# A change to a kernel

A Trainium2 kernel in raw Bass. Each change is traced through the code before it is run; then its result is given, and at the end why.

## The inputs

From the reference program:

~~~python
kernel_name = 'mk_flamingo_gated_d1_seqx_r8_78bc29'
~~~

The reference program's inputs, by name, type and shape:

~~~text
x: float32 [4, 512, 128]
ctx_768: float32 [4, 77, 96]
g_xattn: float32 [1]
g_ffn: float32 [1]
L0_xattn_Wq: float32 [128, 512]
L0_xattn_Wk: float32 [96, 512]
L0_xattn_Wv: float32 [96, 512]
L0_xattn_Wo: float32 [512, 128]
L0_xattn_bo: float32 [128]
L0_ffn_Wr: float32 [128, 8]
L0_ffn_W1: float32 [8, 128, 512]
L0_ffn_b1: float32 [8, 512]
L0_ffn_W2: float32 [8, 512, 128]
L0_ffn_b2: float32 [8, 128]
~~~

## The kernel

This version passes the check below. Parts that the changes do not touch are left out, as marked.

~~~python
from contextlib import ExitStack
import concourse.bass as bass
from concourse import mybir
F32 = mybir.dt.float32
BF16 = mybir.dt.bfloat16
I32 = mybir.dt.int32
ALU = mybir.AluOpType
ACT = mybir.ActivationFunctionType
AX = mybir.AxisListType.X
P = 128
EPS = 1e-5
def flamingo_block(nc, x, ctx_t, g_xattn, g_ffn, Wq_t, Wk_t, Wv_t, Wo, bo, Wr, W1b1, W2, b2, out):
    B, S, D = x.shape
    C, _, L = ctx_t.shape
    INNER = Wq_t.shape[0]
    DH = 64
    H = INNER // DH
    E, F, _ = W2.shape
    assert W1b1.shape == (E, P, F + F // P)
    T = B * S // P
    NPAIR = T // 2
    PAIRS_PER_BATCH = S // P // 2
    HC = INNER // P
    HPC = P // DH
    FC = F // P
    HL = H * L
    HALF = HL // 2
    NCH = -(-HL // P)
    LASTC = HL - (NCH - 1) * P
    BL = B * L
    SCALE = float(DH) ** -0.5
    NTOK = B * S
    REGION = NTOK
    NJ = T + E - 1
    ROW = D + 4
    MEAN, RSTD, GATE, TOKEN = D, D + 1, D + 2, D + 3
    NW = 6
    DROP = float(2 * NTOK)
# ... lines 39 to 42 left out
    scratch = nc.dram_tensor("expert_rows", [E * REGION, ROW], F32, kind="Internal").ap()
    with ExitStack() as es:
        def sb(name, shape, dt=F32):
            return es.enter_context(nc.sbuf_tensor(name, shape, dt))
        def sem(name):
            return es.enter_context(nc.semaphore(name))
# ... lines 49 to 54 left out
        vo = sb("vo", [C, H, D])
        A = sb("A", [P, B * HL])
        vwT = sb("vwT", [P, B, HL])
        vw = sb("vw", [P, B, NCH, D])
        wr_sb = sb("wr_sb", [P, E])
        w2_sb = sb("w2_sb", [P, E * FC * D])
        b2_bc = sb("b2_bc", [P, E * D])
        gates = sb("gates", [P, 2])
        tg = sb("tg", [P, 2])
# ... lines 64 to 88 left out
        rows = sb("rows", [P, T, ROW])
# ... lines 90 to 96 left out
        neg_lmax = sb("neg_lmax", [P, 2])
        below_max = sb("below_max", [P, 2, E])
        is_max = sb("is_max", [P, 2, E])
        first_max = sb("first_max", [P, 2])
        onehot = sb("onehot", [P, 2, E], BF16)
        running = sb("running", [P, T + 1, E], BF16)
        lexp = sb("lexp", [P, 2, E])
        lsum = sb("lsum", [P, 2])
        place = sb("place", [P, 2, E])
        place_i = sb("place_i", [P, 2], I32)
        payload = sb("payload", [P, 2, ROW])
        cnt = sb("cnt", [P, E])
        above = sb("above", [P, E, T])
        ntiles = sb("ntiles", [P, E])
        cum_in = sb("cum_in", [P, E])
        deltas = sb("deltas", [P, 3, E - 1])
        passed = sb("passed", [P, NJ, E - 1])
        picked = sb("picked", [P, 3, NJ, E - 1])
        pick = sb("pick", [P, 3, NJ])
        wanted = sb("wanted", [P, NJ])
# ... lines 117 to 137 left out
        BOUNDED = "the plan keeps every tile inside its expert's region and experts between 0 and E - 1"
        bank = es.enter_context(nc.psum_tensor("bank", [P, 8, 512], F32))
        PT0, PT1, ATT, MISC = 4, 5, 6, 7
        ctx_in, wq_in, wk_in, wv_in, wo_in = (sem(n) for n in ("ctx_in", "wq_in", "wk_in", "wv_in", "wo_in"))
        x_in = [sem(f"x_in{b}") for b in range(B)]
        gates_in, wr_in, bo_in, b2_in, w2_in = (sem(n) for n in ("gates_in", "wr_in", "bo_in", "b2_in", "w2_in"))
        pads_out, bias_row_in = sem("pads_out"), sem("bias_row_in")
        def sems(*names):
            return [sem(n) for n in names]
        def sem2(name):
            return [sem(f"{name}{s}") for s in range(2)]
        def semk(name):
            return [sem(f"{name}{k}") for k in range(NW)]
        memsets, consts, setup_ready, setup_act, setup_dve, tanh_ready, bo4_ready, b2_scaled = sems(
            "memsets", "consts", "setup_ready", "setup_act", "setup_dve", "tanh_ready", "bo4_ready", "b2_scaled")
# ... lines 153 to 164 left out
        rank_ready, rank_read = sems("rank_ready", "rank_read")
        payload_ready = sem2("payload_ready")
        scattered = sem2("scattered")
        cnt_ready, plan_step = sem("cnt_ready"), sem("plan_step")
        erows_in, w1_in = semk("erows_in"), semk("w1_in")
        exn_ready, exT_psum, exT_ready = semk("exn_ready"), semk("exT_psum"), semk("exT_ready")
        h_ready, hbias_ready, hid_ready = semk("h_ready"), semk("hbias_ready"), semk("hid_ready")
        y_ready, ybias_ready, eout_ready, stored = semk("y_ready"), semk("ybias_ready"), semk("eout_ready"), semk("stored")
        HPB = H // HPC
        k_side = [("qk", i, i, ("dve", "act")[i % 2]) for i in range(HPC)]
        k_side += [("A", h, (2 + h) % 8, ("dve", "act")[h % 2]) for h in range(H)]
        v_side = [("vo", i, 4 + i, "dve") for i in range(HPC)]
        v_side += [("vwT", h, (ATT, MISC)[h % 2], "dve") for h in range(H)]
        v_side += [("vw", b, (ATT, MISC, PT0, PT1)[b % 4], ("dve", "act")[b % 2]) for b in range(B)]
        v_side += [("vw_last", 0, ATT, "dve")]
        groups = k_side + v_side
        def emptied(eng, n):
            who = groups[n][3]
            count = sum(1 for g in groups[:n + 1] if g[3] == who)
            eng.wait_ge(setup_act if who == "act" else setup_dve, count)
        def group(what, index):
            return next(n for n, g in enumerate(groups) if g[:2] == (what, index))
        LATE = group("vwT", 5)
        def last_in_bank(b, before):
            return max((n for n, g in enumerate(groups[:before]) if g[2] == b), default=None)
        def empty(eng, src_bank, what, i):
            act = eng is nc.scalar
            def copy(dst, src, scale=None):
                if act:
                    return nc.scalar.activation(dst, src, ACT.Copy, scale=1.0 if scale is None else scale)
                if scale is None:
                    return nc.vector.tensor_copy(dst, src)
                return nc.vector.tensor_scalar(dst, src, scale, None, ALU.mult)
# ... lines 198 to 209 left out
        def fixed_wait(eng):
            eng.wait_ge(consts, 1)
        def one(t, lo=0, hi=D):
            return lambda tensor: tensor[:, bass.ds(t, 1), lo:hi].rearrange("p o d -> p (o d)")
        LOOP = (4, NPAIR - 2)
        def pairs(eng, pair):
            for j in range(LOOP[0]):
                pair(j)
            with eng.Fori(*LOOP) as j:
                pair(j)
            pair(NPAIR - 2)
            pair(NPAIR - 1)
        def runs(j, lag=0, ahead=0):
            return not isinstance(j, int) or (j >= lag and j + ahead < NPAIR)
        def normalise_x(dve, p, first=False):
            if not first:
                dve.wait_ge(xT_ready, p)
            for i in range(2):
                step = nc.vector.tensor_scalar(xn[:, i, :], one(2 * p + i)(x_sb), one(2 * p + i, 0, 1)(mv1),
                                               rstd1[:, bass.ds(2 * p + i, 1)], ALU.subtract, ALU.mult)
            step.then_inc(xn_ready, 1)
        def copy_xT(dve, p):
            dve.wait_ge(xT_ready, p + 1)
            nc.vector.tensor_copy(xnT[:, :, :].rearrange("p i k -> p (i k)"), bank[:, MISC, 0:2 * P]).then_inc(xnT_ready, 1)
        def head_max(dve, p, s):
            dve.wait_ge(scores_ready[s], p + 1)
            nc.vector.tensor_reduce(negmax[:, s, :].rearrange("p (b h) -> p b h", b=2),
                                    bank[:, 2 * s:2 * s + 2, 0:HALF].rearrange("p b (h l) -> p b h l", l=L),
                                    AX, ALU.max, negate=True).then_inc(max_ready[s], 1)
        def invert_sums(dve, p, s):
            dve.wait_ge(exp_ready[s], p + 1)
            nc.vector.reciprocal(rsum[:, s, :], expsum[:, s, :]).then_inc(rsum_ready[s], 1)
        def residual(dve, p, s):
            dve.wait_ge(attn_ready[s], p + 1)
            nc.vector.tensor_tensor(one(2 * p + s)(rows), bank[:, ATT, 0:D], one(2 * p + s)(x_sb), ALU.add)\
                .then_inc(resid_ready[s], 1)
        def residual_stats(dve, p, s):
            fixed_wait(dve)
            dve.wait_ge(resid_ready[s], p + 1)
            nc.vector.bn_stats(stats2[:, s, :], one(2 * p + s)(rows)).then_inc(stats2_ready[s], 1)
        def aggregate_x2(dve, r):
            for i in range(2):
                fixed_wait(dve)
                dve.wait_ge(stats2_ready[i], r + 1)
                step = nc.vector.bn_aggr(mv2[:, i, :], stats2[:, i, :])
            step.then_inc(mv2_ready, 1)
        def normalise_x2(dve, r):
            dve.wait_ge(rstd2_ready, r + 1)
            for i in range(2):
                step = nc.vector.tensor_scalar(xn2[:, i, :], one(2 * r + i)(rows), mv2[:, i, 0:1], mv2[:, i, 1:2],
                                               ALU.subtract, ALU.mult)
            step.then_inc(xn2_ready, 1)
            nc.vector.tensor_copy(rows[:, bass.ds(2 * r, 2), MEAN:RSTD + 1], mv2[:, :, :]).then_inc(stats_in_rows, 1)
        def copy_x2T(dve, r):
            dve.wait_ge(x2T_ready, r + 1)
            nc.vector.tensor_copy(xn2T[:, :, :].rearrange("p i k -> p (i k)"), bank[:, MISC, 0:2 * P]).then_inc(xn2T_ready, 1)
        def by_expert(v):
            return v.unsqueeze(1).to_broadcast([P, 2, E])
        def by_token(v):
            return v.unsqueeze(2).to_broadcast([P, 2, E])
        def router_logits():
            return bank[:, MISC, 0:2 * E].rearrange("p (i e) -> p i e", i=2)
        def max_logit(dve, r):
            dve.wait_ge(logits_ready, r + 1)
            nc.vector.tensor_reduce(neg_lmax[:, :], router_logits(), AX, ALU.max, negate=True).then_inc(neg_lmax_ready, 1)
        def subtract_max(dve, r):
            dve.wait_ge(neg_lmax_ready, r + 1)
            if not (isinstance(r, int) and r < 1):
                dve.wait_ge(lexp_ready, r)
            nc.vector.tensor_tensor(below_max[:, :, :], router_logits(), by_token(neg_lmax[:, :]), ALU.add).then_inc(below_ready, 1)
        def mark_maxima(dve, r):
            dve.wait_ge(below_ready, r + 1)
            nc.vector.scalar_tensor_tensor(is_max[:, :, :], below_max[:, :, :], 0.0, by_expert(rev[:, :]),
                                           ALU.is_equal, ALU.mult).then_inc(marks_ready, 1)
        def first_maximum(dve, r):
            dve.wait_ge(marks_ready, r + 1)
            nc.vector.tensor_reduce(first_max[:, :], is_max[:, :, :], AX, ALU.max).then_inc(first_ready, 1)
        def mark_expert(dve, r):
            dve.wait_ge(first_ready, r + 1)
            nc.vector.tensor_tensor(onehot[:, :, :], by_expert(rev[:, :]), by_token(first_max[:, :]), ALU.is_equal)\
                .then_inc(onehot_ready, 1)
        def count_tokens(dve, r, i):
            dve.wait_ge(running_ready[0], r + 1) if i else dve.wait_ge(onehot_ready, r + 1)
            nc.vector.tensor_tensor(one(2 * r + i + 1, 0, E)(running), one(2 * r + i, 0, E)(running),
                                    onehot[:, i, :], ALU.add).then_inc(running_ready[i], 1)
        def own_rank(dve, r, b=MISC):
            dve.wait_ge(rank_ready, r + 1)
            nc.vector.tensor_tensor(place[:, :, :], bank[:, b, 0:2 * E].rearrange("p (i e) -> p i e", i=2),
                                    onehot[:, :, :], ALU.mult).then_inc(rank_read, 1)
        def sum_exps(dve, r):
            dve.wait_ge(lexp_ready, r + 1)
            nc.vector.reduce_sum(lsum[:, :], lexp[:, :, :], AX).then_inc(lsum_ready, 1)
        def gate(dve, r):
            dve.wait_ge(lsum_ready, r + 1)
            nc.vector.reciprocal(rows[:, bass.ds(2 * r, 2), GATE:GATE + 1], lsum[:, :].unsqueeze(2)).then_inc(gate_ready, 1)
        def send_payload(dve, r, i):
            if not (isinstance(r, int) and r < 1):
                dve.wait_ge(scattered[i], 16 * r)
            dve.wait_ge(rank_read, r + 1)
            nc.vector.tensor_reduce(place_i[:, i:i + 1], place[:, i, :], AX, ALU.max)
            dve.wait_ge(gate_ready, r + 1)
            dve.wait_ge(stats_in_rows, r + 1)
            nc.vector.tensor_copy(payload[:, i, :], one(2 * r + i, 0, ROW)(rows)).then_inc(payload_ready[i], 1)
        def slots(eng, slot, table=None, lag=0):
            def three(j, k, q, n=3):
                at = [None] * n
                skip = lag if isinstance(j, int) and j < lag else 0
                if table is not None:
                    _, at[skip:] = nc.values_load_multi_w_load_instructions(
                        table[0:1, bass.ds(j + skip - lag, n - skip)], engines=[eng.engine], min_val=0,
                        max_val=table_end[table.name], skip_runtime_bounds_check_because=BOUNDED)
                for i in range(n):
                    slot(j + i, (k + i) % NW, q + (k + i) // NW, at[i])
            def peeled(lo, hi):
                for j in range(lo, hi, 3):
                    three(j, j % NW, j // NW, min(3, hi - j))
            peeled(0, NW + 1)
            with eng.Fori(1, (NJ - 4) // NW) as q:
                for k in range(1, NW + 1, 3):
                    three(NW * q + k, k, q)
            peeled((NJ - 4) // NW * NW + 1, NJ)
        block = es.enter_context(nc.Block())
        @block.sync
        def _(sp):
# ... lines 334 to 342 left out
            for e in range(E):
                sp.dma_start(scratch[e * REGION:e * REGION + P, :], pad[:, :]).then_inc(pads_out, 16)
            sp.wait_ge(bo4_ready, 1)
            sp.dma_start(vw[LASTC:LASTC + 1, :, NCH - 1, :], bo4[:, :, :]).then_inc(bias_row_in, 16)
            sp.dma_start(b2_bc[:, :], b2.rearrange("(o e) d -> o (e d)", o=1).partition_broadcast(P)).then_inc(b2_in, 16)
            sp.dma_start(w2_sb[:, :].rearrange("p (e c d) -> p e c d", e=E, c=FC),
                         W2.rearrange("e (c p) d -> p e c d", p=P)).then_inc(w2_in, 16)
            def where(j, what, n):
                _, at = nc.values_load_multi_w_load_instructions(
                    where_i[0:1, what:what + 1, bass.ds(j, n)].rearrange("p o n -> p (o n)"), engines=[sp.engine],
                    min_val=0, max_val=(E * REGION - P, (E - 1) * P)[what], skip_runtime_bounds_check_because=BOUNDED)
                return at
            def load_w1(k, at):
                sp.dma_start(w1_sb[:, k, :], W1b1.rearrange("e p f -> (e p) f")[bass.ds(at, P), :]).then_inc(w1_in[k], 16)
            def load_rows(k, at):
                sp.dma_start(erows[:, k, :], scratch[bass.ds(at, P), :]).then_inc(erows_in[k], 16)
            def load_three(j, k, q, n=3):
                w1_at, rows_at = where(j, 1, n), where(j, 0, n)
                for i in range(n):
                    sp.wait_ge(hbias_ready[k + i], q)
                    load_w1(k + i, w1_at[i])
                    sp.wait_ge(eout_ready[k + i], q)
                    load_rows(k + i, rows_at[i])
# ... lines 366 to 370 left out
            for i in range(2):
                sp.wait_ge(scattered[i], 16 * NPAIR)
            load_rows(0, rows_at[0])
            for k in range(1, NW):
# ... lines 375 to 382 left out
        def _(pool):
            nc.gpsimd.memset(ones_bf[:, :], 1.0).then_inc(memsets, 1)
            nc.gpsimd.memset(ident[:, :], 0.0).then_inc(memsets, 1)
            nc.gpsimd.memset(tri[:, :], 1.0).then_inc(memsets, 1)
            nc.gpsimd.memset(region_at[:, :], 0.0).then_inc(memsets, 1)
            nc.gpsimd.memset(pad[:, :], 0.0).then_inc(memsets, 1)
            nc.gpsimd.memset(minus_half[:, :], -0.5).then_inc(consts, 1)
            nc.gpsimd.memset(eps[:, :], EPS).then_inc(consts, 1)
            pool.wait_ge(memsets, 4)
            nc.gpsimd.affine_select(out=ident[:, :], in_=ident[:, :], compare_op=ALU.not_equal, fill=1.0,
                                    base=0, pattern=[[-1, P]], channel_multiplier=1).then_inc(consts, 1)
            nc.gpsimd.affine_select(out=tri[:, :], in_=tri[:, :], compare_op=ALU.is_gt, fill=0.0,
                                    base=0, pattern=[[1, P]], channel_multiplier=-1).then_inc(consts, 1)
            def count_up(dst, step, n, base=0, per_partition=0):
                nc.gpsimd.iota(dst, [[step, n]], base=base, channel_multiplier=per_partition,
                               allow_small_or_imprecise_dtypes=True).then_inc(consts, 1)
# ... lines 399 to 404 left out
            count_up(rows[:, :, TOKEN:TOKEN + 1].rearrange("p t o -> p (t o)"), P, T, per_partition=1)
            nc.gpsimd.memset(ones8[:, :], 1.0).then_inc(consts, 1)
            nc.gpsimd.memset(running[:, 0, :], 0.0).then_inc(consts, 1)
            nc.gpsimd.memset(probs[:, :, HL:HL + 1], 1.0).then_inc(consts, 1)
            pool.wait_ge(consts, CONSTS)
            for n, (lo, hi) in enumerate(((0, S // P), (S // P, T))):
                pool.wait_ge(var1_ready, n + 1)
                nc.gpsimd.tensor_tensor(rstd1[:, lo:hi], rstd1[:, lo:hi], minus_half[:, lo:hi], ALU.pow).then_inc(rstd1_ready, 1)
            def normalise(p, s):
                pool.wait_ge(rsum_ready[s], p + 1)
                v = probs[:, s, 0:HL].rearrange("p (h l) -> p h l", h=H)
                nc.gpsimd.tensor_tensor(v, v, rsum[:, s, :].unsqueeze(2).to_broadcast([P, H, L]), ALU.mult)\
                    .then_inc(probs_ready[s], 1)
            def invert_std(r):
                pool.wait_ge(mv2_ready, r + 1)
                nc.gpsimd.tensor_tensor(var2[:, :].unsqueeze(2), mv2[:, :, 1:2], eps[:, :].unsqueeze(2), ALU.add)\
                    .then_inc(var2_ready, 1)
                pool.wait_ge(var2_ready, r + 1)
                nc.gpsimd.tensor_tensor(mv2[:, :, 1:2], var2[:, :].unsqueeze(2), minus_half[:, 0:2].unsqueeze(2), ALU.pow)\
                    .then_inc(rstd2_ready, 1)
            def scatter(i, placed):
                fixed_wait(pool)
                pool.wait_ge(payload_ready[i], placed)
                nc.gpsimd.indirect_dma_start(scratch, bass.IndirectOffsetOnAxis(place_i[:, i:i + 1], 0),
                                             payload[:, i, :], None,
                                             bounds_check=E * REGION - 1, oob_is_err=False)\
                    .then_inc(scattered[i], 16)
            def pair(j, placed):
                normalise(j, 0)
                if runs(j, lag=3):
                    scatter(0, placed)
                normalise(j, 1)
                if runs(j, lag=1):
                    invert_std(j - 1)
                if runs(j, lag=3):
                    scatter(1, placed)
            pool.wait_ge(pads_out, 16 * E)
            for j in range(LOOP[0]):
                pair(j, j - 2)
            with pool.Fori(LOOP[0] - 2, LOOP[1] - 2) as placed:
                pair(placed + 2, placed)
            pair(NPAIR - 2, NPAIR - 4)
            pair(NPAIR - 1, NPAIR - 3)
            scatter(0, NPAIR - 2)
            scatter(1, NPAIR - 2)
            invert_std(NPAIR - 1)
            for placed in (NPAIR - 1, NPAIR):
                for i in range(2):
                    scatter(i, placed)
            def store(k, uses):
                fixed_wait(pool)
                pool.wait_ge(eout_ready[k], uses)
                nc.gpsimd.indirect_dma_start(out_rows, bass.IndirectOffsetOnAxis(token_i[:, k:k + 1], 0),
                                             eout[:, k, :], None, bounds_check=NTOK - 1, oob_is_err=False)\
                    .then_inc(stored[k], 16)
            with pool.Fori(1, NJ // NW + 1) as uses:
                for k in range(NW):
                    store(k, uses)
            for k in range(NJ % NW):
                store(k, NJ // NW + 1)
            for k in range(NW):
                pool.wait_ge(stored[k], 16 * len(range(k, NJ, NW)))
        @block.scalar
        def _(act):
            act.dma_start(wqT[:, :, :], Wq_t.rearrange("(c p) d -> p c d", p=P)).then_inc(wq_in, 16)
            act.dma_start(gates[:, 0:1], g_xattn.rearrange("(o g) -> o g", o=1).partition_broadcast(P)).then_inc(gates_in, 16)
            act.dma_start(gates[:, 1:2], g_ffn.rearrange("(o g) -> o g", o=1).partition_broadcast(P)).then_inc(gates_in, 16)
            act.dma_start(bo_row[:, :], bo.rearrange("(o d) -> o d", o=1)).then_inc(bo_in, 16)
            act.dma_start(wr_sb[:, :], Wr).then_inc(wr_in, 16)
            act.wait_ge(gates_in, 32)
            nc.scalar.activation(tg[:, :], gates[:, :], ACT.Tanh).then_inc(tanh_ready, 1)
            def exps(p, s):
                act.wait_ge(max_ready[s], p + 1)
                if not (isinstance(p, int) and p < 1):
                    act.wait_ge(pT_ready[s], p)
                for h in range(H):
                    src = bank[:, 2 * s + h // (H // 2), (h % (H // 2)) * L:(h % (H // 2) + 1) * L]
                    step = nc.scalar.activation(probs[:, s, h * L:(h + 1) * L], src, ACT.Exp,
                                                bias=negmax[:, s, h:h + 1], accum_out=expsum[:, s, h:h + 1])
                step.then_inc(exp_ready[s], 1)
            def copy_probsT(p, s):
                act.wait_ge(pT_ready[s], p + 1)
                nc.scalar.activation(probsT[:, s, 0:NCH - 1, :].rearrange("p c k -> p (c k)"),
                                     bank[:, PT0, :], ACT.Copy)
                nc.scalar.activation(probsT[0:LASTC + 1, s, NCH - 1, :], bank[0:LASTC + 1, PT1, 0:P], ACT.Copy)\
                    .then_inc(probsT_ready[s], 1)
            def router_exps(r):
                act.wait_ge(below_ready, r + 1)
                if not (isinstance(r, int) and r < 1):
                    act.wait_ge(lsum_ready, r)
                nc.scalar.activation(lexp[:, :, :].rearrange("p i e -> p (i e)"),
                                     below_max[:, :, :].rearrange("p i e -> p (i e)"), ACT.Exp).then_inc(lexp_ready, 1)
            def pair(j):
                exps(j, 1)
                copy_probsT(j, 0)
                if runs(j, ahead=1):
                    exps(j + 1, 0)
                if runs(j, lag=2):
                    router_exps(j - 2)
                if isinstance(j, int) and j < 1:
                    act.wait_ge(b2_in, 16)
                    act.wait_ge(tanh_ready, 1)
                    nc.scalar.activation(b2_bc[:, :], b2_bc[:, :], ACT.Copy, scale=tg[:, 1:2]).then_inc(b2_scaled, 1)
                copy_probsT(j, 1)
                if isinstance(j, int) and j < 1:
                    empty_groups(LATE, len(groups))
            def empty_groups(lo, hi):
                for n in range(lo, hi):
                    what, i, b, who = groups[n]
                    if who == "act":
                        act.wait_ge(setup_ready, n + 1)
                        empty(nc.scalar, b, what, i).then_inc(setup_act, 1)
            empty_groups(0, LATE)
            exps(0, 0)
            pairs(act, pair)
            router_exps(NPAIR - 2)
            router_exps(NPAIR - 1)
            nc.scalar.activation(gelu_warm[:, :], ident[:, 0:1], ACT.Gelu)
            def copy_rowsT(k, uses):
                act.wait_ge(exT_psum[k], uses)
                if k < 2 and isinstance(uses, int) and uses < 2:
                    pass
                else:
                    act.wait_ge(h_ready[(k - 2) % NW], uses - (k < 2))
                nc.scalar.activation(exT[:, k % 2, :], bank[:, k % 2, 0:P], ACT.Copy).then_inc(exT_ready[k], 1)
            def gelu(k, uses):
                act.wait_ge(hbias_ready[k], uses)
                if not (k < 2 and isinstance(uses, int) and uses < 2):
                    act.wait_ge(y_ready[(k - 2) % NW], uses - (k < 2))
                nc.scalar.activation(hid[:, k % 2, :, :].rearrange("p c k -> p (c k)"),
                                     hbias[:, k % 2, :, :].rearrange("p c k -> p (c k)"), ACT.Gelu)\
                    .then_inc(hid_ready[k], 1)
            def slot(j, k, q, _):
                if not isinstance(j, int) or j + 2 < NJ:
                    copy_rowsT((k + 2) % NW, q + 1 + (k + 2) // NW)
                if not isinstance(j, int) or j + 1 < NJ:
                    gelu((k + 1) % NW, q + 1 + (k + 1) // NW)
# ... lines 542 to 546 left out
        def _(pe):
            def setup(lo, hi):
                for n in range(lo, hi):
                    what, i, b, _ = groups[n]
                    if (prev := last_in_bank(b, n)) is not None:
                        emptied(pe, prev)
                    if what in ("qk", "vo"):
                        pe.wait_ge(wk_in if what == "qk" else wv_in, 16)
                        pe.wait_ge(wq_in if what == "qk" else wo_in, 16)
                        w, m = (wkT, wqT) if what == "qk" else (wvT, wo_sb)
                        at = i * DH
                        for c in range(HC):
                            step = nc.tensor.matmul(bank[0:C, b, c * D:(c + 1) * D], w[at:at + DH, c, :], m[at:at + DH, c, :],
                                                    start=True, stop=True)
                    elif what in ("A", "vwT"):
                        emptied(pe, group("qk" if what == "A" else "vo", i % HPC))
                        pe.wait_ge(ctx_in, 16)
                        w = qk if what == "A" else vo
                        step = nc.tensor.matmul(bank[:, b, 0:BL], w[:, i % HPC * HPB + i // HPC, :], ctxT[:, :], start=True, stop=True)
                    elif what == "vw":
                        emptied(pe, group("vwT", H - 2))
                        emptied(pe, group("vwT", H - 1))
                        for c in range(NCH - 1):
                            step = nc.tensor.transpose(bank[:, b, c * P:(c + 1) * P], vwT[:, i, c * P:(c + 1) * P], ident[:, :])
                    else:
                        for k in range(B):
                            step = nc.tensor.transpose(bank[0:LASTC, b, k * P:(k + 1) * P], vwT[:, k, (NCH - 1) * P:HL], ident[:, :])
                    step.then_inc(setup_ready, 1)
            def transpose_x(p, guard=None):
                pe.wait_ge(xn_ready, p + 1)
                if guard is not None:
                    pe.wait_ge(*guard)
                for i in range(2):
                    step = nc.tensor.transpose(bank[:, MISC, i * P:(i + 1) * P], xn[:, i, :], ident[:, :])
                step.then_inc(xT_ready, 1)
            def scores(p, s):
                pe.wait_ge(xnT_ready, p + 1)
                if not (isinstance(p, int) and p < 1):
                    pe.wait_ge(exp_ready[s], p)
                for half in range(2):
                    step = nc.tensor.matmul(bank[:, 2 * s + half, 0:HALF], xnT[:, s, :],
                                            A[:, bass.ds(p // PAIRS_PER_BATCH * HL + half * HALF, HALF)],
                                            start=True, stop=True)
                step.then_inc(scores_ready[s], 1)
            def transpose_probs(p, s):
                pe.wait_ge(probs_ready[s], p + 1)
                if isinstance(p, int) and p < 2 and s == 0:
                    emptied(pe, last_in_bank(PT0, (LATE, len(groups))[p]))
                    emptied(pe, last_in_bank(PT1, (LATE, len(groups))[p]))
                if not (isinstance(p, int) and p < 1 and s == 0):
                    pe.wait_ge(probsT_ready[1 - s], p + s)
                for c in range(NCH - 1):
                    nc.tensor.transpose(bank[:, PT0, c * P:(c + 1) * P], probs[:, s, c * P:(c + 1) * P], ident[:, :])
                nc.tensor.transpose(bank[0:LASTC + 1, PT1, 0:P], probs[:, s, (NCH - 1) * P:HL + 1], ident[:, :])\
                    .then_inc(pT_ready[s], 1)
            def attend(p, s):
                pe.wait_ge(probsT_ready[s], p + 1)
                if isinstance(p, int) and p < 1 and s == 0:
                    pe.wait_ge(bias_row_in, 16)
                    emptied(pe, last_in_bank(ATT, len(groups)))
                    emptied(pe, len(groups) - 1)
                else:
                    pe.wait_ge(resid_ready[1 - s], p + s)
                for c in range(NCH):
                    k = P if c < NCH - 1 else LASTC + 1
                    step = nc.tensor.matmul(bank[:, ATT, 0:D], probsT[0:k, s, c, :],
                                            vw[0:k, bass.ds(p // PAIRS_PER_BATCH, 1), c, :].rearrange("p o d -> p (o d)"),
                                            start=c == 0, stop=c == NCH - 1)
                step.then_inc(attn_ready[s], 1)
            def transpose_x2(r, guard):
                pe.wait_ge(xn2_ready, r + 1)
                pe.wait_ge(*guard)
                for i in range(2):
                    step = nc.tensor.transpose(bank[:, MISC, i * P:(i + 1) * P], xn2[:, i, :], ident[:, :])
                step.then_inc(x2T_ready, 1)
            def router(r):
                pe.wait_ge(xn2T_ready, r + 1)
                pe.wait_ge(wr_in, 16)
                for i in range(2):
                    step = nc.tensor.matmul(bank[:, MISC, i * E:(i + 1) * E], xn2T[:, i, :], wr_sb[:, :], start=True, stop=True)
                step.then_inc(logits_ready, 1)
            def ranks(r, b=MISC):
                pe.wait_ge(onehot_ready, r + 1)
                pe.wait_ge(running_ready[0], r + 1)
# ... lines 631 to 637 left out
            def pair(j):
                if runs(j, ahead=1):
                    scores(j + 1, 0)
                if runs(j, lag=2):
                    transpose_x2(j - 2, (rank_read, j - 2) if runs(j, lag=3) else (xnT_ready, j + 2))
                transpose_probs(j, 0)
                if runs(j, lag=1):
                    attend(j - 1, 1)
                if runs(j, lag=2):
                    router(j - 2)
                if runs(j, ahead=1):
                    scores(j + 1, 1)
                if runs(j, ahead=2):
                    if isinstance(j, int) and j < 1:
                        emptied(pe, last_in_bank(MISC, LATE))
                    transpose_x(j + 2, (below_ready, j - 1) if runs(j, lag=2) else (xnT_ready, j + 2))
                transpose_probs(j, 1)
                if isinstance(j, int) and j < 1:
                    pe.wait_ge(xnT_ready, 3)
                    setup(LATE, group("vw", 0))
                    pe.wait_ge(probsT_ready[1], 1)
                    setup(group("vw", 0), len(groups))
                attend(j, 0)
                if runs(j, lag=2):
                    if runs(j, ahead=2):
                        pe.wait_ge(xnT_ready, j + 3)
                    ranks(j - 2)
            def warm_up(n):
                for _ in range(n):
                    nc.tensor.matmul(bank[:, 0, :], ones_bf[:, :], ones_bf[:, :].unsqueeze(1).to_broadcast([P, 4, P]),
                                     start=True, stop=True)
            pe.wait_ge(memsets, 1)
            warm_up(14)
            pe.wait_ge(consts, CONSTS)
            setup(0, len(k_side))
            emptied(pe, last_in_bank(MISC, len(k_side)))
            transpose_x(0)
            setup(len(k_side), len(k_side) + 1)
            for b in range(4):
                emptied(pe, last_in_bank(b, len(k_side)))
            emptied(pe, group("A", H - 1))
            emptied(pe, group("A", H - 2))
            scores(0, 0)
            scores(0, 1)
            transpose_x(1, (xnT_ready, 1))
            setup(len(k_side) + 1, len(k_side) + HPC)
            pe.wait_ge(xnT_ready, 2)
            setup(len(k_side) + HPC, LATE)
            pairs(pe, pair)
            r = NPAIR - 1
            transpose_x2(r - 1, (rank_read, r - 1))
            attend(r, 1)
            router(r - 1)
            transpose_x2(r, (below_ready, r))
            ranks(r - 1, PT0)
            router(r)
            ranks(r)
            pe.wait_ge(running_ready[1], NPAIR)
            nc.tensor.matmul(bank[:, PT1, 0:E], ones_bf[:, :], running[:, T, :], start=True, stop=True).then_inc(cnt_ready, 1)
            warm_up(25)
            def transpose_rows(k, uses):
                pe.wait_ge(exn_ready[k], uses)
                if not (k < 2 and isinstance(uses, int) and uses < 2):
                    pe.wait_ge(exT_ready[(k - 2) % NW], uses - (k < 2))
                nc.tensor.transpose(bank[:, k % 2, 0:P], exn[:, k % 2, :], ident[:, :]).then_inc(exT_psum[k], 1)
# ... lines 703 to 711 left out
            def outputs(k, uses, w2_at):
                pe.wait_ge(hid_ready[k], uses)
                if not (k < 2 and isinstance(uses, int) and uses < 2):
                    pe.wait_ge(ybias_ready[(k - 2) % NW], uses - (k < 2))
                for c in range(FC):
                    step = nc.tensor.matmul(bank[:, 4 + k % 2, 0:D], hid[:, k % 2, c, :],
                                            w2_sb[:, bass.ds(w2_at + c * D, D)], start=c == 0, stop=c == FC - 1)
                step.then_inc(y_ready[k], 1)
# ... lines 720 to 724 left out
            def slot(j, k, q, w2_at):
                if not isinstance(j, int) or j + 2 < NJ:
                    transpose_rows((k + 2) % NW, q + 1 + (k + 2) // NW)
                if not isinstance(j, int) or j + 1 < NJ:
                    hidden((k + 1) % NW, q + 1 + (k + 1) // NW)
                outputs(k, q + 1, w2_at)
            slots(pe, slot, w2_at_i)
        @block.vector
        def _(dve):
            def statistics(t):
                nc.vector.bn_stats(stats1[:, t, :], x_sb[:, t, :]).then_inc(stats1_ready, 1)
            def aggregate(lo, hi):
                for t in range(lo, hi):
                    dve.wait_ge(stats1_ready, t + 1)
                    nc.vector.bn_aggr(mv1[:, t, :], stats1[:, t, :]).then_inc(mv1_ready, 1)
                dve.wait_ge(mv1_ready, hi)
                nc.vector.tensor_scalar(rstd1[:, lo:hi].unsqueeze(2), mv1[:, lo:hi, 1:2], EPS, None, ALU.add)\
                    .then_inc(var1_ready, 1)
            def empty_group(g):
                dve.wait_ge(setup_ready, g + 1)
                empty(nc.vector, groups[g][2], *groups[g][:2]).then_inc(setup_dve, 1)
            TB = S // P
            dve.wait_ge(x_in[0], 16)
# ... lines 748 to 750 left out
            k_dve = [g for g in range(len(k_side)) if groups[g][3] == "dve"]
            assert len(k_dve) == B + 1
            for n, g in enumerate(k_dve):
                empty_group(g)
                if n == 1:
                    dve.wait_ge(rstd1_ready, 1)
                    normalise_x(dve, 0, True)
                if n >= 1 and n < B:
                    dve.wait_ge(x_in[n], 16)
                    for t in range(n * TB, (n + 1) * TB):
                        statistics(t)
            copy_xT(dve, 0)
            normalise_x(dve, 1)
            aggregate(TB, T)
            head_max(dve, 0, 0)
            copy_xT(dve, 1)
            empty_group(len(k_side))
            head_max(dve, 0, 1)
            dve.wait_ge(bo_in, 16)
            dve.wait_ge(tanh_ready, 1)
            nc.vector.tensor_scalar(bo4[:, :, :], bo_row[:, :].unsqueeze(1).to_broadcast([1, B, D]), tg[0:1, 0:1],
                                    None, ALU.mult).then_inc(bo4_ready, 1)
            for g in range(len(k_side) + 1, LATE):
                if g == group("vwT", 2):
                    invert_sums(dve, 0, 0)
                empty_group(g)
            dve.wait_ge(rstd1_ready, 2)
            dve.wait_ge(consts, CONSTS)
            def pair(j):
                if isinstance(j, int) and j < 1:
                    invert_sums(dve, j, 1)
                if runs(j, lag=1):
                    residual(dve, j - 1, 0)
                if runs(j, lag=3):
                    own_rank(dve, j - 3)
                if runs(j, lag=1):
                    residual_stats(dve, j - 1, 0)
                if runs(j, lag=3):
                    sum_exps(dve, j - 3)
                if runs(j, ahead=1):
                    head_max(dve, j + 1, 0)
                if runs(j, lag=3):
                    gate(dve, j - 3)
                    send_payload(dve, j - 3, 0)
                if not (isinstance(j, int) and j < 1):
                    invert_sums(dve, j, 1)
                if runs(j, lag=2):
                    copy_x2T(dve, j - 2)
                if runs(j, ahead=2):
                    normalise_x(dve, j + 2)
                if runs(j, lag=3):
                    send_payload(dve, j - 3, 1)
                if runs(j, lag=1):
                    residual(dve, j - 1, 1)
                if runs(j, lag=2):
                    max_logit(dve, j - 2)
                if runs(j, lag=1):
                    residual_stats(dve, j - 1, 1)
                if runs(j, lag=2):
                    subtract_max(dve, j - 2)
                if runs(j, lag=1):
                    aggregate_x2(dve, j - 1)
                if runs(j, lag=2):
                    mark_maxima(dve, j - 2)
                if runs(j, ahead=1):
                    head_max(dve, j + 1, 1)
                if runs(j, lag=2):
                    first_maximum(dve, j - 2)
                if runs(j, ahead=2):
                    copy_xT(dve, j + 2)
                if isinstance(j, int) and j < 1:
                    for g in range(LATE, len(groups)):
                        if groups[g][3] == "dve":
                            empty_group(g)
                if runs(j, ahead=1):
                    invert_sums(dve, j + 1, 0)
                if runs(j, lag=2):
                    mark_expert(dve, j - 2)
                    count_tokens(dve, j - 2, 0)
                    count_tokens(dve, j - 2, 1)
                if runs(j, lag=1):
                    normalise_x2(dve, j - 1)
# ... lines 833 to 857 left out
            for i in range(2):
                send_payload(dve, r - 1, i)
            max_logit(dve, r)
            subtract_max(dve, r)
            mark_maxima(dve, r)
            first_maximum(dve, r)
            mark_expert(dve, r)
            count_tokens(dve, r, 0)
            count_tokens(dve, r, 1)
            sum_exps(dve, r)
            own_rank(dve, r)
            gate(dve, r)
            send_payload(dve, r, 0)
            steps = [0]
            def plan(step):
                step.then_inc(plan_step, 1)
                steps[0] += 1
            def need():
                dve.wait_ge(plan_step, steps[0])
            dve.wait_ge(cnt_ready, 1)
            plan(nc.vector.tensor_tensor(above[:, :, :], bank[:, PT1, 0:E].unsqueeze(2).to_broadcast([P, E, T]),
                                         tile_edge[:, :].unsqueeze(1).to_broadcast([P, E, T]), ALU.is_gt))
            plan(nc.vector.tensor_copy(cnt[:, :], bank[:, PT1, 0:E]))
            send_payload(dve, r, 1)
            need()
            plan(nc.vector.reduce_sum(ntiles[:, :], above[:, :, :], AX))
            plan(nc.vector.tensor_copy(deltas[:, 0, :], ones8[:, 0:E - 1]))
            plan(nc.vector.tensor_tensor(deltas[:, 2, :], cnt[:, 1:E], cnt[:, 0:E - 1], ALU.subtract))
            need()
            plan(nc.vector.tensor_tensor_scan(cum_in[:, :], ones8[:, :], ntiles[:, :], 0.0, ALU.mult, ALU.add))
            plan(nc.vector.tensor_scalar(deltas[:, 1, :], ntiles[:, 0:E - 1], float(P), None, ALU.mult))
            plan(nc.vector.tensor_scalar(first_free[:, :], cnt[:, 0:1], float(-P), None, ALU.add))
            need()
            plan(nc.vector.tensor_tensor(passed[:, :, :], tile_no[:, :].unsqueeze(2).to_broadcast([P, NJ, E - 1]),
                                         cum_in[:, 0:E - 1].unsqueeze(1).to_broadcast([P, NJ, E - 1]), ALU.is_ge))
            need()
            plan(nc.vector.tensor_tensor(picked[:, :, :, :], passed[:, :, :].unsqueeze(1).to_broadcast([P, 3, NJ, E - 1]),
# ... lines 895 to 920 left out
            def normalise_rows(k, uses):
                dve.wait_ge(erows_in[k], 16 * uses)
                if not (k < 2 and isinstance(uses, int) and uses < 2):
                    dve.wait_ge(exT_psum[(k - 2) % NW], uses - (k < 2))
                nc.vector.tensor_scalar(exn[:, k % 2, :], erows[:, k, 0:D], erows[:, k, MEAN:MEAN + 1], erows[:, k, RSTD:RSTD + 1],
                                        ALU.subtract, ALU.mult).then_inc(exn_ready[k], 1)
            def add_b1(k, uses):
                dve.wait_ge(h_ready[k], uses)
                if not (k < 2 and isinstance(uses, int) and uses < 2):
                    dve.wait_ge(hid_ready[(k - 2) % NW], uses - (k < 2))
                nc.vector.tensor_tensor(hbias[:, k % 2, :, :], bank[:, 2 + k % 2, :].rearrange("p (c k) -> p c k", c=FC),
                                        w1_sb[:, k, F:F + FC].unsqueeze(2).to_broadcast([P, FC, P]),
                                        ALU.add).then_inc(hbias_ready[k], 1)
            def finish(j, k, uses, b2_at):
# ... lines 935 to 939 left out
                nc.vector.scalar_tensor_tensor(ybias[:, k % 2, :], bank[:, 4 + k % 2, 0:D], tg[:, 1:2],
                                               b2_bc[:, bass.ds(b2_at, D)], ALU.mult, ALU.add).then_inc(ybias_ready[k], 1)
                dve.wait_ge(ybias_ready[k], uses)
                nc.vector.scalar_tensor_tensor(eout[:, k, :], ybias[:, k % 2, :], erows[:, k, GATE:GATE + 1], erows[:, k, 0:D],
                                               ALU.mult, ALU.add).then_inc(eout_ready[k], 1)
            def slot(j, k, q, b2_at):
                whole = not isinstance(j, int)
# ... lines 947 to 950 left out
                if whole or j + 1 < NJ:
                    add_b1((k + 1) % NW, q + 1 + (k + 1) // NW)
            dve.wait_ge(b2_scaled, 1)
            for k in range(3):
                normalise_rows(k, 1)
# ... lines 956 to 961 left out
EXPERTS_PLANNED = 12
ROWS_PLANNED = 16
PLAN_STEPS = 23
CONSTS = 14
_INS = ['x', 'ctx_t', 'g_xattn', 'g_ffn', 'Wq_t', 'Wk_t', 'Wv_t', 'L0_xattn_Wo', 'L0_xattn_bo',
        'L0_ffn_Wr', 'W1b1', 'L0_ffn_W2', 'L0_ffn_b2']
_OUTS = [((4, 512, 128), 'float32')]
def kernel(**inputs):
# ... lines 970 to 982 left out
    for name in _INS:
        a = _np.ascontiguousarray(laid[name])
        arrays[f"in_{name}_dram"] = a
        args.append(nc.dram_tensor(f"in_{name}_dram", a.shape, _mybir.dt.from_np(a.dtype), kind="ExternalInput").ap())
    for i, (shape, dtype) in enumerate(_OUTS):
        dt = _mybir.dt.from_np(_np.dtype(dtype))
        args.append(nc.dram_tensor(f"out_{i}_dram", shape, dt, kind="ExternalOutput").ap())
# ... lines 990 to 994 left out
~~~

## The check

Each version is built for the chip and then run in the instruction-level simulator with its race detector on. The run must end, and the outputs must be finite and agree with the reference within bounds. A version can fail by a data race, a semaphore race, a deadlock, NaN or inf, wrong values, a read of memory that it has not written, or a refusal by the build. The simulator fills memory that was never written with NaN and refuses most reads of bytes that still belong to an earlier tile.

## Change 1, to the kernel above

~~~diff
--- before.py
+++ after.py
@@ -103,8 +103,9 @@
         lexp = sb("lexp", [P, 2, E])
         lsum = sb("lsum", [P, 2])
         place = sb("place", [P, 2, E])
-        place_i = sb("place_i", [P, 2], I32)
-        payload = sb("payload", [P, 2, ROW])
+        LAST = 2
+        place_i = sb("place_i", [P, LAST + 2], I32)
+        payload = sb("payload", [P, LAST + 2, ROW])
         cnt = sb("cnt", [P, E])
         above = sb("above", [P, E, T])
         ntiles = sb("ntiles", [P, E])
@@ -174,9 +175,9 @@
         k_side = [("qk", i, i, ("dve", "act")[i % 2]) for i in range(HPC)]
         k_side += [("A", h, (2 + h) % 8, ("dve", "act")[h % 2]) for h in range(H)]
         v_side = [("vo", i, 4 + i, "dve") for i in range(HPC)]
-        v_side += [("vwT", h, (ATT, MISC)[h % 2], "dve") for h in range(H)]
-        v_side += [("vw", b, (ATT, MISC, PT0, PT1)[b % 4], ("dve", "act")[b % 2]) for b in range(B)]
+        v_side += [("vwT", h, (PT0, PT1, ATT, MISC, PT0, MISC, ATT, MISC)[h], "dve") for h in range(H)]
         v_side += [("vw_last", 0, ATT, "dve")]
+        v_side += [("vw", b, (MISC, PT0, PT1, ATT)[b], ("dve", "act")[b % 2]) for b in range(B)]
         groups = k_side + v_side
         def emptied(eng, n):
             who = groups[n][3]
@@ -302,14 +303,14 @@
         def gate(dve, r):
             dve.wait_ge(lsum_ready, r + 1)
             nc.vector.reciprocal(rows[:, bass.ds(2 * r, 2), GATE:GATE + 1], lsum[:, :].unsqueeze(2)).then_inc(gate_ready, 1)
-        def send_payload(dve, r, i):
-            if not (isinstance(r, int) and r < 1):
+        def send_payload(dve, r, i, buf=0):
+            if not (isinstance(r, int) and r < 1 or buf == LAST):
                 dve.wait_ge(scattered[i], 16 * r)
             dve.wait_ge(rank_read, r + 1)
-            nc.vector.tensor_reduce(place_i[:, i:i + 1], place[:, i, :], AX, ALU.max)
+            nc.vector.tensor_reduce(place_i[:, buf + i:buf + i + 1], place[:, i, :], AX, ALU.max)
             dve.wait_ge(gate_ready, r + 1)
             dve.wait_ge(stats_in_rows, r + 1)
-            nc.vector.tensor_copy(payload[:, i, :], one(2 * r + i, 0, ROW)(rows)).then_inc(payload_ready[i], 1)
+            nc.vector.tensor_copy(payload[:, buf + i, :], one(2 * r + i, 0, ROW)(rows)).then_inc(payload_ready[i], 1)
         def slots(eng, slot, table=None, lag=0):
             def three(j, k, q, n=3):
                 at = [None] * n
@@ -422,11 +423,11 @@
                 pool.wait_ge(var2_ready, r + 1)
                 nc.gpsimd.tensor_tensor(mv2[:, :, 1:2], var2[:, :].unsqueeze(2), minus_half[:, 0:2].unsqueeze(2), ALU.pow)\
                     .then_inc(rstd2_ready, 1)
-            def scatter(i, placed):
+            def scatter(i, placed, buf=0):
                 fixed_wait(pool)
                 pool.wait_ge(payload_ready[i], placed)
-                nc.gpsimd.indirect_dma_start(scratch, bass.IndirectOffsetOnAxis(place_i[:, i:i + 1], 0),
-                                             payload[:, i, :], None,
+                nc.gpsimd.indirect_dma_start(scratch, bass.IndirectOffsetOnAxis(place_i[:, buf + i:buf + i + 1], 0),
+                                             payload[:, buf + i, :], None,
                                              bounds_check=E * REGION - 1, oob_is_err=False)\
                     .then_inc(scattered[i], 16)
             def pair(j, placed):
@@ -438,6 +439,11 @@
                     invert_std(j - 1)
                 if runs(j, lag=3):
                     scatter(1, placed)
+                if isinstance(j, int) and j == 1:
+                    pool.wait_ge(b2_in, 16)
+                    pool.wait_ge(tanh_ready, 1)
+                    nc.gpsimd.tensor_tensor(b2_bc[:, :], b2_bc[:, :], tg[:, 1:2].to_broadcast([P, E * D]), ALU.mult)\
+                        .then_inc(b2_scaled, 1)
             pool.wait_ge(pads_out, 16 * E)
             for j in range(LOOP[0]):
                 pair(j, j - 2)
@@ -446,11 +452,12 @@
             pair(NPAIR - 2, NPAIR - 4)
             pair(NPAIR - 1, NPAIR - 3)
             scatter(0, NPAIR - 2)
+            invert_std(NPAIR - 1)
             scatter(1, NPAIR - 2)
-            invert_std(NPAIR - 1)
-            for placed in (NPAIR - 1, NPAIR):
-                for i in range(2):
-                    scatter(i, placed)
+            for i in range(2):
+                scatter(i, NPAIR - 1)
+            for i in range(2):
+                scatter(i, NPAIR, LAST)
             def store(k, uses):
                 fixed_wait(pool)
                 pool.wait_ge(eout_ready[k], uses)
@@ -501,10 +508,6 @@
                     exps(j + 1, 0)
                 if runs(j, lag=2):
                     router_exps(j - 2)
-                if isinstance(j, int) and j < 1:
-                    act.wait_ge(b2_in, 16)
-                    act.wait_ge(tanh_ready, 1)
-                    nc.scalar.activation(b2_bc[:, :], b2_bc[:, :], ACT.Copy, scale=tg[:, 1:2]).then_inc(b2_scaled, 1)
                 copy_probsT(j, 1)
                 if isinstance(j, int) and j < 1:
                     empty_groups(LATE, len(groups))
@@ -604,9 +607,13 @@
                 if isinstance(p, int) and p < 1 and s == 0:
                     pe.wait_ge(bias_row_in, 16)
                     emptied(pe, last_in_bank(ATT, len(groups)))
-                    emptied(pe, len(groups) - 1)
+                    emptied(pe, group("vw_last", 0))
+                    emptied(pe, group("vw", 0))
                 else:
                     pe.wait_ge(resid_ready[1 - s], p + s)
+                if isinstance(p, int) and p == PAIRS_PER_BATCH and s == 0:
+                    emptied(pe, group("vw", B - 2))
+                    emptied(pe, group("vw", B - 1))
                 for c in range(NCH):
                     k = P if c < NCH - 1 else LASTC + 1
                     step = nc.tensor.matmul(bank[:, ATT, 0:D], probsT[0:k, s, c, :],
@@ -654,9 +661,9 @@
                 transpose_probs(j, 1)
                 if isinstance(j, int) and j < 1:
                     pe.wait_ge(xnT_ready, 3)
-                    setup(LATE, group("vw", 0))
+                    setup(LATE, group("vw", 1))
                     pe.wait_ge(probsT_ready[1], 1)
-                    setup(group("vw", 0), len(groups))
+                    setup(group("vw", 1), len(groups))
                 attend(j, 0)
                 if runs(j, lag=2):
                     if runs(j, ahead=2):
@@ -678,10 +685,13 @@
             emptied(pe, group("A", H - 1))
             emptied(pe, group("A", H - 2))
             scores(0, 0)
+            setup(len(k_side) + 1, len(k_side) + HPC)
             scores(0, 1)
             transpose_x(1, (xnT_ready, 1))
-            setup(len(k_side) + 1, len(k_side) + HPC)
+            in_misc = group("vwT", 3)
+            setup(len(k_side) + HPC, in_misc)
             pe.wait_ge(xnT_ready, 2)
+            setup(in_misc, LATE)
             setup(len(k_side) + HPC, LATE)
             pairs(pe, pair)
             r = NPAIR - 1
@@ -761,24 +771,24 @@
                         statistics(t)
             copy_xT(dve, 0)
             normalise_x(dve, 1)
+            vo = len(k_side)
+            dve.wait_ge(tanh_ready, 1)
+            empty_group(vo)
+            head_max(dve, 0, 0)
+            empty_group(vo + 1)
             aggregate(TB, T)
-            head_max(dve, 0, 0)
             copy_xT(dve, 1)
-            empty_group(len(k_side))
             head_max(dve, 0, 1)
+            for g in range(vo + HPC, LATE):
+                empty_group(g)
+                if g == vo + HPC + 2:
+                    invert_sums(dve, 0, 0)
             dve.wait_ge(bo_in, 16)
-            dve.wait_ge(tanh_ready, 1)
             nc.vector.tensor_scalar(bo4[:, :, :], bo_row[:, :].unsqueeze(1).to_broadcast([1, B, D]), tg[0:1, 0:1],
                                     None, ALU.mult).then_inc(bo4_ready, 1)
-            for g in range(len(k_side) + 1, LATE):
-                if g == group("vwT", 2):
-                    invert_sums(dve, 0, 0)
-                empty_group(g)
             dve.wait_ge(rstd1_ready, 2)
             dve.wait_ge(consts, CONSTS)
             def pair(j):
-                if isinstance(j, int) and j < 1:
-                    invert_sums(dve, j, 1)
                 if runs(j, lag=1):
                     residual(dve, j - 1, 0)
                 if runs(j, lag=3):
@@ -792,8 +802,7 @@
                 if runs(j, lag=3):
                     gate(dve, j - 3)
                     send_payload(dve, j - 3, 0)
-                if not (isinstance(j, int) and j < 1):
-                    invert_sums(dve, j, 1)
+                invert_sums(dve, j, 1)
                 if runs(j, lag=2):
                     copy_x2T(dve, j - 2)
                 if runs(j, ahead=2):
@@ -867,7 +876,7 @@
             sum_exps(dve, r)
             own_rank(dve, r)
             gate(dve, r)
-            send_payload(dve, r, 0)
+            send_payload(dve, r, 0, LAST)
             steps = [0]
             def plan(step):
                 step.then_inc(plan_step, 1)
@@ -878,7 +887,7 @@
             plan(nc.vector.tensor_tensor(above[:, :, :], bank[:, PT1, 0:E].unsqueeze(2).to_broadcast([P, E, T]),
                                          tile_edge[:, :].unsqueeze(1).to_broadcast([P, E, T]), ALU.is_gt))
             plan(nc.vector.tensor_copy(cnt[:, :], bank[:, PT1, 0:E]))
-            send_payload(dve, r, 1)
+            send_payload(dve, r, 1, LAST)
             need()
             plan(nc.vector.reduce_sum(ntiles[:, :], above[:, :, :], AX))
             plan(nc.vector.tensor_copy(deltas[:, 0, :], ones8[:, 0:E - 1]))
~~~

### Trace

1. Hunks in order.
- `place_i` and `payload` grow from 2 to 4 columns (`LAST = 2`).
- `v_side`: vwT banks become PT0, PT1, ATT, MISC, PT0, MISC, ATT, MISC; `vw_last` (ATT) moves before the four `vw`, now in MISC, PT0, PT1, ATT.
- `send_payload` and `scatter` take `buf`.
- Pool `pair` at j == 1 scales `b2_bc` and increments `b2_scaled`; the tail is reordered, with the last pair in `LAST`.
- Act: the old scaling is removed.
- PE `attend`: waits on `vw_last`, `vw` 0 and, at p == 2, `vw` 2 and 3.
- PE `pair(0)`: the setup split moves to `vw` 1.
- PE prologue: vo 1 is earlier, and vwT setup is split at `in_misc`.
- DVE prologue: vo, head_max, vwT and bo4 are reordered; `invert_sums(0, 1)` moves.
- DVE tail: the last payloads use `LAST`.

2. Numbers. The output is (4, 512, 128), so B=4, S=512, T=16, NPAIR=8 and PAIRS_PER_BATCH=2. The vwT tuple and the assertion `len(k_dve) == B + 1` give H=8, HPC=2 and HPB=4. Groups: qk 0-1, A 2-9, vo 10-11, vwT 12-19, `vw_last` 20, vw 21-24. LATE = group("vwT", 5) = 17. DVE empties 5 of k_side, so setup_dve reaches 6, 7 for vo, 8 to 15 for vwT, 16 for `vw_last`, 17 for vw 0 and 18 for vw 2.

3. Payload. Can DVE overwrite a payload still being scattered? For r=7 it writes columns 2 and 3, used only once, so the skipped `scattered` wait protects nothing there. Pool's last call is `scatter(i, NPAIR, LAST)` after `payload_ready[i]` >= 8. For r=6 the buffer is 0 and `scattered[i]` >= 96 is still awaited. Each `scattered[i]` receives 8 increments of 16, matching sync's `16 * NPAIR`. The new columns are fully written before use.

4. b2 scaling. Pool waits `b2_in` 16 and `tanh_ready` 1, then multiplies in SBUF, which the engine may access. One increment of `b2_scaled` remains, and DVE waits for it before its expert phase. `b2_in` depends on sync's `bo4_ready`, which DVE raises before its pair(0); DVE needs no Pool work from pair 1 to get there, so no cycle arises here.

5. DVE prologue order. PE now issues transpose_x(0), vo 0, scores(0,0), vo 1, scores(0,1), transpose_x(1). DVE runs copy_xT(0), normalise 1, vo 0, head_max(0,0), vo 1, copy_xT(1), head_max(0,1). Every DVE wait on PE there names a PE step that does not itself wait on a later DVE step. `invert_sums(0, 1)` now follows head_max(1, 0), whose scores(1, 0) needs only exp_ready[0] = 1 and xnT 2. That move holds.

6. `attend` at p=2 selects `vw` batch 1. The waits are `vw` 2 (DVE) and `vw` 3 (Act). The Act count for `vw` 3 includes `vw` 1, since `emptied` counts every Act group up to it. Batch 1 is therefore covered. Batch 0 is covered by `emptied(pe, group("vw", 0))`.

7. PE prologue, run by hand. The result contains
`setup(len(k_side) + HPC, in_misc)`,
`pe.wait_ge(xnT_ready, 2)`,
`setup(in_misc, LATE)`,
`setup(len(k_side) + HPC, LATE)`.
in_misc = group("vwT", 3) = 15. The first call emits groups 12, 13, 14, and the third line emits 15, 16. The last line, kept as context, emits 12 to 16 once more. Does anything make this repeat harmless?

8. Guards of the repeat. For n=12, bank PT0, `last_in_bank(4, 12)` is vo 0 (group 10), so the wait is setup_dve >= 6. It also waits for vo 0 emptied and `ctx_in`. All of that was met before group 12 ran first. Group 16 wrote PT0 immediately before, and DVE must read it in `empty_group(16)` after setup_ready >= 17. The repeated matmul of group 12 writes `bank[:, PT0, 0:BL]` with no wait for setup_dve 12. Nothing orders DVE's read of group 16 against that write. The same holds for PT1 (group 13 read, then rewritten), ATT (14) and MISC (15): the repeats wait only for the earlier occupants vo 1, A 4 and A 5. The Trainium skill's PSUM page says engines meeting in one bank and quadrant collide unless a semaphore separates them; the chip does not arbitrate.

9. Counter effect. After the first pass setup_ready is 17, and after the repeat it is 22. In pair(0) DVE's `empty_group(17)` waits for 18, which the repeat already satisfies, while group 17 itself is signalled at 23. DVE's read of MISC for group 17 is thus not ordered after PE's write. Groups 18 to 20 suffer likewise. No count falls short, and all increments come from PE in order, so this is neither a hang nor ambiguous increments.

10. `vw_last` before `vw`. The `else` branch of setup transposes `vwT[:, k, (NCH - 1) * P:HL]` with no explicit wait. Its only guard is `last_in_bank(ATT, 20)`, group 18 (vwT 6), setup_dve >= 14. vwT 7 is emptied at 15. Previously the `vw` groups ran first and waited for H - 1. The index `i % HPC * HPB + i // HPC` gives head 7 for i=7, the highest head, which would fill the last columns. The destination of the copy is in the part of `empty` left out, so this is a second probable unordered read of SBUF, not relied on alone.

11. Other banks. Does the LATE transpose work share MISC safely? `emptied(pe, last_in_bank(MISC, LATE))` names group 15 before transpose_x(2), and `pe.wait_ge(xnT_ready, 3)` precedes group 17. This sharing is sound apart from step 9. Banks PT0 and PT1 in transpose_probs(0, 0) wait for groups 16 and 13, yet not specifically for anything after the repeat; PE itself is the writer in both cases.

12. Weighing. The repeat of groups 12 to 16 is met first, in the prologue, and lacks ordering on every schedule: PE rewrites PT0 while DVE's read of group 16 is unguarded. Step 9 and step 10 follow later. Wrong values could result as well, but the race detector should object earlier. The forecast is a data race in PSUM between PE and DVE.

Verdict before the run: it fails with a data race (chance of passing: 3 in 100).

### Result

The version failed with a data race.

~~~text
PsumBankConflict: PSUM bank conflict (core 0): PE WRITE(bank) and the earlier DVE READ(bank) both use PSUM bank 5, partitions 0-31, and nothing orders them: the earlier instruction is DVE instruction #51 and engine PE is only synchronized with DVE instructions through #50.
Prior Instruction I-2409 : DVE TensorCopy wait:S[setup_ready]>=14 out=[dt.float32@vwT_set+77:[[2464, 128], [616, 4], [1, 77]]] in=[dt.float32@bank_set+2560:[[4096, 128], [1, 308]]]  update:S[setup_dve]++1
Current Instruction I-1082 :  PE Matmult wait:S[ctx_in]>=16 out=[dt.float32@bank_set+2560:[[4096, 128], [1, 308]]] in=[dt.float32@ctxT_set:[[308, 96], [1, 308]], dt.float32@vo_set+512:[[1024, 96], [1, 128]]] start_tensor_calc=True stop_tensor_calc=True tile_size=(128, 128) tile_position=(0, 0)  update:S[setup_ready]++1
~~~

## Trying a fix

Steps 7 and 8 found this: the repeat of group 13 rewrites bank 5, PT1, unordered after DVE #51, the `setup_ready` >= 14 copy; PE knows only #50. The repeated call must go. Step 10's `vw_last` also needs a wait for `vwT` 7, whose columns 539-615 it reads.

~~~diff
--- before.py
+++ after.py
@@ -573,4 +573,5 @@
                             step = nc.tensor.transpose(bank[:, b, c * P:(c + 1) * P], vwT[:, i, c * P:(c + 1) * P], ident[:, :])
                     else:
+                        emptied(pe, group("vwT", H - 1))
                         for k in range(B):
                             step = nc.tensor.transpose(bank[0:LASTC, b, k * P:(k + 1) * P], vwT[:, k, (NCH - 1) * P:HL], ident[:, :])
@@ -693,5 +694,4 @@
             pe.wait_ge(xnT_ready, 2)
             setup(in_misc, LATE)
-            setup(len(k_side) + HPC, LATE)
             pairs(pe, pair)
             r = NPAIR - 1
~~~

Each group is now emitted once, so `setup_ready` is 17 before pair 0 and group n again raises it to n + 1. The added wait asks for `setup_dve` >= 15, which DVE reaches by emptying group 19, already issued by PE, so no cycle arises. The early and late halves keep their bank guards. The remaining risk is a fault in the left-out tail or in `empty`, hidden until now. Chance of passing: 88 in 100.

The patched version passed the check.

The run confirms that both edits together pass; neither was tested alone, and the patched version was not run on a chip. The removal cures the reported fault and gives up nothing of the change. The cause states the need of `vwT` 7 as fact, though it rests on the left-out part of `empty`, so it is likely. If so, the added wait is needed order: `vw_last` then waits for one more DVE copy.

## Why change 1 failed

The Trainium skill's PSUM page says that two engines on one bank and quadrant need an order between them. Before the change each group was emitted once, behind a `last_in_bank` guard wherever an earlier group had used its bank, and `vw_last` came after the `vw` groups, which had waited for `group("vwT", H - 1)`.

A chip could be harmed: if the two accesses overlap in time, the PSUM page says a collision raises an error and readers mostly get wrong data. The extra increments also release later DVE reads early.

The trace in hindsight. The forecast was right, for the right cause. Steps 7 and 8 decided it.

Step 12 is true that "PE rewrites PT0 while DVE's read of group 16 is unguarded", but that is not the pair reported: the message names the bank that step 8 listed second.

Step 9 is too narrow in "Groups 18 to 20 suffer likewise": setup_ready 22 also meets the wait of group 21 (`vw` 0). Groups 22 to 24 are released five increments early too: group 22 waits for 23, which group 17 signals.

Step 10 rested on the left-out part of `empty`. The message shows vwT 1 written at `vwT_set+77`, so vwT 7 likely fills columns 539 to 615, inside the last chunk, 512 to 615. With that layout the gap is real, though no run showed it; the patched version has the added wait.

To carry over. When a setup range is split into sub-ranges, check that the old full-range call is gone, since a repeat rewrites banks under stale guards and inflates the shared counter. When a group moves ahead of others, list the waits it inherited from them.
